# A change to a kernel

A Trainium2 kernel in raw Bass. Each change is traced through the code before it is run; then its result is given, and at the end why.

## The inputs

From the reference program:

~~~python
kernel_name = 'mk_early_fusion_d1_tok_img1024_r4_65bcc5'
~~~

The reference program's inputs, by name, type and shape:

~~~text
x: float32 [32, 1, 256, 256]
txt: float32 [32, 77, 256]
L0_attn_W_qkv: float32 [768, 256]
L0_attn_b_qkv: float32 [768]
L0_attn_W_out: float32 [256, 256]
L0_attn_b_out: float32 [256]
L0_ffn_fast_b: float32 [16, 16]
L0_ffn_w_fc: float32 [1024, 256]
L0_ffn_w_proj: float32 [256, 1024]
L0_ffn_u: float32 [1024, 16]
L0_ffn_v: float32 [16, 256]
L0_ffn_gate: float32 []
~~~

## The kernel

This version passes the check below. Parts that the changes do not touch are left out, as marked.

~~~python
from contextlib import ExitStack
import numpy as np
import concourse.bass as bass
# ... lines 4 to 9 stand in the diff
AX = mybir.AxisListType
B, IMG, TXT, D = 32, 256, 77, 256
S = IMG + TXT
P = 128
ROWS = [P, P, S - 2 * P]
NT = len(ROWS)
SP3 = NT * P
H, HD = 16, 16
HID, RANK = 1024, 16
NC = D // P
NM = HID // P
HALF = H // 2
EPS = 1e-5
Q_PARTS = [0, 0, 1, 1, 0, 2]
K_PARTS = [0, 1, 0, 1, 2, 0]
# ... lines 25 to 33 stand in the diff
    ("otok3", "prev"), ("v0", "own"), ("v1", "own"), ("v2", "own"),
    ("xt0", "next"), ("xt1", "next"), ("ont0", "prev"), ("ont1", "prev"),
    ("qk0", "next"), ("proj0", "prev"), ("proj1", "prev"),
    ("otok0", "own"), ("x2t0", "prev"), ("x2t1", "prev"), ("qk1", "next"), ("qk2", "next"),
    ("qk3", "next"), ("ffn0", "prev"), ("ffn1", "prev"), ("ffn2", "prev"), ("ffn3", "prev"),
    ("otok1", "own"), ("ffn4", "prev"), ("ffn5", "prev"), ("ffn6", "prev"), ("ffn7", "prev"),
]
# ... lines 41 to 47 stand in the diff
        return ("own", "prev", "late", "next")
    here = (("own", 0 <= it < B), ("prev", 1 <= it <= B), ("late", 2 <= it <= B + 1), ("next", it < B - 1))
    return tuple(p for p, on in here if on)
def uses_in(k, it, before=None):
    n = 0
    for name, part in USES:
        if name == before:
            break
        n += BANK_OF[name] == k and part in parts_of(it)
    return n
# ... lines 58 to 66 stand in the diff
            return ctx.enter_context(nc.sbuf_tensor(name, shape, dt))
        def psum(name):
# ... lines 69 to 82 stand in the diff
        edges = sb("edges", [P, 2, 2, IMG])
        h_new = sb("h_new", [P, NT, D])
        h_bias = sb("h_bias", [P, NT, D])
        h_old = sb("h_old", [P, NT, D])
        stats = sb("stats", [P, 2, NT, 6])
        moments = sb("moments", [P, 2, NT, 2])
# ... lines 89 to 97 stand in the diff
        v_sb = sb("v_sb", [P, NT, H, 32])
        nscore = sb("nscore", [P, 2, NT, S])
        nmax = sb("nmax", [P, 2, NT])
        probs = sb("probs", [P, 2, NT, S])
        probsT = sb("probsT", [P, RING, NT, S])
# ... lines 103 to 126 stand in the diff
        scale2 = sb("scale2", [P, NC])
        half2 = sb("half2", [P, 2, NC])
        score_ps = [psum(f"score_ps{t}") for t in range(NT)]
        turn_ps = [psum("turn_ps0"), psum("turn_ps1")]
        o_ps = psum("o_ps")
        bank = [psum(f"bank{k}") for k in range(BANKS)]
        waits_met = sem("waits_met")
        weights_loaded = sem("weights_loaded")
        pool_step = sem("pool_step")
        consts_ready = sem("consts_ready")
        rows_ready = sem("rows_ready")
        dve_step = sem("dve_step")
# ... lines 139 to 144 stand in the diff
        edges_ready = sem("edges_ready")
        edges_abs = sem("edges_abs")
        edges_sum = sem("edges_sum")
        tokens_ready = sem("tokens_ready")
        stats_done = [sem("stats1_done"), sem("stats2_done")]
        moments_done = [sem("moments1_done"), sem("moments2_done")]
        eps_added = [sem("eps1_added"), sem("eps2_added")]
        rstd_ready = [sem("rstd1_ready"), sem("rstd2_ready")]
        xn_ready = sem("xn_ready")
# ... lines 154 to 159 stand in the diff
        low_part_ready = sem("low_part_ready")
        aug_loaded = [sem("aug_loaded0"), sem("aug_loaded1")]
        scores_ready = sem("scores_ready")
        scores_taken = sem("scores_taken")
        probs_ready = sem("probs_ready")
        turned = [sem("turned0"), sem("turned1")]
        turned_taken = [sem("turned_taken0"), sem("turned_taken1")]
# ... lines 167 to 172 stand in the diff
            n = bank_uses_before(name, it)
            if not (isinstance(n, int) and n == 0):
                eng.wait_ge(drained[BANK_OF[name]], n)
        def take_wait(eng, name, it):
            eng.wait_ge(filled[BANK_OF[name]], bank_uses_before(name, it) + 1)
        def wait_alone(eng, semaphore, value):
            eng.wait_ge(semaphore, value)
            if not isinstance(value, int):
                eng.sem_inc(waits_met, 1)
        def step_taken(eng, name, it):
# ... lines 183 to 188 stand in the diff
            if isinstance(b, int) and b == 0:
                return None
            return b - 1, s - lag + H
# ... lines 192 to 201 left out
        def has(part, it):
            return part in parts_of(it)
        block = ctx.enter_context(nc.Block())
# ... lines 205 to 213 stand in the diff
                (bias_row[:, 0:D], bv), (bias_row[:, D:2 * D], bo), (bias_row[:, 2 * D:2 * D + 1], gate),
            ]
            sp.sem_inc(stored, 32)
            for dst, src in loads:
                sp.dma_start(dst, src).then_inc(weights_loaded, 16)
            sp.wait_ge(consts_ready, 1)
            def load_tokens(n):
                img = x[n, 0]
                sp.dma_start(imgA[:, :, 0:IMG], img.rearrange("(t p) c -> p t c", p=P)).then_inc(tokens_loaded, 16)
                sp.dma_start(imgB[:, 0, 0:IMG], img[1:P + 1, :]).then_inc(tokens_loaded, 16)
                sp.dma_start(imgB[0:112, 1, 0:IMG], img[P + 1:P + 113, :]).then_inc(tokens_loaded, 16)
                sp.dma_start(imgB[112:127, 1, 0:IMG], img[P + 113:IMG, :]).then_inc(tokens_loaded, 16)
                sp.dma_start(h_new[0:TXT, 2, :], txt[n]).then_inc(tokens_loaded, 16)
            def load_aug(half):
                for aug, parts, block_ in ((q_aug, Q_PARTS, half), (k_aug, K_PARTS, 2 + half)):
                    for i, part in enumerate(parts):
                        sp.dma_start(aug[HD * i:HD * (i + 1), HALF * half:HALF * (half + 1), :],
                                     qk_parts[:, part, block_, :]).then_inc(aug_loaded[half], 16)
            def body(it):
                if has("next", it):
                    if not (isinstance(it, int) and it == -1):
                        wait_alone(sp, xn_ready, it + 1)
# ... lines 236 to 243 stand in the diff
                if has("own", it):
                    wait_alone(sp, h_bias_ready, it + 1)
                    if has("prev", it):
                        step_taken(sp, "proj1", it)
                    sp.dma_start(h_old[:, :, :], h_bias[:, :, :]).then_inc(h_old_loaded, 16)
                if has("next", it):
                    wait_alone(sp, low_part_ready, it + 2)
                    if has("own", it):
                        wait_alone(sp, scores_ready, it * (NT * H) + NT * HALF)
                    load_aug(0)
                    if has("own", it):
                        wait_alone(sp, scores_ready, it * (NT * H) + NT * H)
                    load_aug(1)
            iterations(sp, body)
            sp.wait_ge(stored, 32 * (B + 1))
        @block.gpsimd
        def _(pool):
# ... lines 261 to 265 left out
            pool.memset(v_sb[:, :, :, HD + 1:32], 0.0)
            pool.memset(mhalf[:, :], -0.5).then_inc(consts_ready, 1)
            pool.memset(ident[:, :], 0.0).then_inc(pool_step, 1)
            pool.iota(dist_i, pattern=[[1, BW]], base=-2 * P, channel_multiplier=-1).then_inc(pool_step, 1)
# ... lines 270 to 276 stand in the diff
            pool.wait_ge(rows_ready, 2)
            def make_rstd(k, n):
                wait_alone(pool, moments_done[k], n + 1)
                pool.tensor_scalar(var_eps[:, k, :], moments[:, k, :, 1], EPS, None, ALU.add).then_inc(eps_added[k], 1)
                pool.wait_ge(eps_added[k], n + 1)
                pool.tensor_tensor(rstd[:, k, :], var_eps[:, k, :], mhalf[:, :], ALU.pow).then_inc(rstd_ready[k], 1)
            def squares(it, chunks):
# ... lines 284 to 291 stand in the diff
                    pool.wait_ge(tokens_loaded, nxt * 80 + 80)
                    pool.tensor_tensor(edges[:, 0, :, :], imgA[:, :, 0:IMG], imgB[:, :, 1:IMG + 1],
                                       ALU.subtract)
                    pool.tensor_tensor(edges[:, 1, :, :], imgB[:, :, 0:IMG], imgA[:, :, 1:IMG + 1],
                                       ALU.subtract).then_inc(edges_ready, 1)
                    pool.wait_ge(edges_abs, nxt + 1)
                    pool.tensor_tensor(edges[:, 0, :, :], edges[:, 0, :, :], edges[:, 1, :, :],
                                       ALU.add).then_inc(edges_sum, 1)
# ... lines 300 to 317 stand in the diff
                if has("next", it):
                    if has("own", it):
                        pool.wait_ge(h_old_loaded, it * 16 + 16)
                    pool.tensor_tensor(h_bias[:, :, :], h_new[:, :, :],
                                       bias_bc[:, 1:2, :].to_broadcast([P, NT, D]),
                                       ALU.add).then_inc(h_bias_ready, 1)
            iterations(pool, body)
# ... lines 325 to 336 stand in the diff
                act.activation(probsT[0:rows(u), h % RING, u, :], turn_ps[k][0:rows(u), 0:S],
                               ACT.Copy).then_inc(turned_taken[k], 1)
            def exps(b, h):
                for t in range(NT):
                    act.wait_ge(scores_taken, b * (NT * H) + NT * h + t + 1)
                    if t == 0 and not (isinstance(b, int) and b == 0 and h < 2):
                        two = lagged(b, h, 2)
# ... lines 344 to 346 left out
                    act.activation(probs[0:rows(t), h % 2, t, :], nscore[0:rows(t), h % 2, t, :], ACT.Exp,
                                   bias=nmax[0:rows(t), h % 2, t:t + 1], scale=-1.0).then_inc(probs_ready, 1)
            def body(it):
                nxt, prv = it + 1, it - 1
                for s in range(H):
                    two = lagged(it, s, 2)
# ... lines 353 to 360 left out
                    if s % 4 == 3 and (got := lagged(it, s, 7)) and (has("own", it) or (s == 3 and it == B)):
# ... lines 362 to 364 left out
                        if not (isinstance(b, int) and b == 0 and g == 0):
                            pb, pg = (b, g - 1) if g else (b - 1, 3)
                            take_wait(act, f"otok{pg}", pb + 1 if pg >= 2 else pb)
                        act.activation(oT[:, 0:S], o_ps[:, 0:S], ACT.Copy).then_inc(o_taken, 1)
                    if s == 1 and has("next", it):
                        act.wait_ge(edges_ready, nxt + 1)
# ... lines 371 to 390 stand in the diff
        def _(dve):
            steps = [0]
            def step(ins):
                steps[0] += 1
                ins.then_inc(dve_step, 1)
# ... lines 396 to 422 stand in the diff
                              ALU.mult).then_inc(drained[0], 1)
            for m in range(NM):
                k = m % 2
# ... lines 426 to 445 stand in the diff
                    if t == 0 and not (isinstance(b, int) and b == 0 and h < 2):
# ... lines 447 to 454 stand in the diff
                    last = dve.bn_stats(stats[:, k, t, :], src[:, t, :])
                last.then_inc(stats_done[k], 1)
                wait_alone(dve, stats_done[k], n + 1)
                for t in range(NT):
                    last = dve.bn_aggr(moments[:, k, t, :], stats[:, k, t, :])
                last.then_inc(moments_done[k], 1)
            def normalize(k, dst, src, n, ready):
                dve.wait_ge(rstd_ready[k], n + 1)
                dve.wait_ge(moments_done[k], n + 1)
                for t in range(NT):
                    last = dve.tensor_scalar(dst[:, t, :], src[:, t, :], moments[:, k, t, 0:1],
                                             rstd[:, k, t:t + 1], ALU.subtract, ALU.mult)
                last.then_inc(ready, 1)
            def head_outputs(b, g, it):
                name = f"otok{g}"
                take_wait(dve, name, it)
                k = BANK_OF[name]
                ps = bank[k][:, 0:SP3].rearrange("p (t j c) -> p t j c", t=NT, j=4)
                dve.reciprocal(recip[:, :, :], ps[:, :, :, HD]).then_inc(recip_ready, 1)
                dve.wait_ge(recip_ready, b * 4 + g + 1)
                dve.tensor_tensor(o_norm[:, :, 64 * g:64 * g + 64].rearrange("p t (j c) -> p t j c", j=4),
                                  ps[:, :, :, 0:HD],
                                  recip[:, :, :].rearrange("p t (j c) -> p t j c", c=1).to_broadcast([P, NT, 4, HD]),
                                  ALU.mult).then_inc(drained[k], 1)
            def body(it):
                nxt, prv = it + 1, it - 1
                for s in range(H):
                    if has("own", it):
                        bias_and_max(it, s, (0, 1))
                    if (two := lagged(it, s, 2)) and (has("own", it) or (s < 2 and it == B)):
# ... lines 485 to 489 left out
                        dve.tensor_copy(probsT[0:rows(1), h % RING, 1, :],
                                        turn_ps[k][0:rows(1), 0:S]).then_inc(turned_taken[k], 1)
# ... lines 492 to 495 left out
                    if s == 3 and has("next", it):
                        dve.wait_ge(tokens_ready, nxt + 1)
                        layer_norm(0, h_new, nxt)
                    if s == 4:
                        if has("prev", it):
                            head_outputs(prv, 3, it)
                        if has("own", it):
                            for t in range(NT):
                                take(f"v{t}", it, lambda ps: dve.tensor_tensor(
                                    v_sb[:, t, :, 0:HD], ps[:, 0:D].rearrange("p (h c) -> p h c", h=H),
# ... lines 506 to 514 stand in the diff
                            h_mid[:, 0:2, :].rearrange("p t d -> p (t d)"), ps[:, :],
                            h_old[:, 0:2, :].rearrange("p t d -> p (t d)"), ALU.add))
                        take("proj1", it, lambda ps: dve.tensor_tensor(h_mid[:, 2, :], ps[:, 0:D],
                                                                       h_old[:, 2, :], ALU.add))
                        step_taken(dve, "proj1", it)
                        layer_norm(1, h_mid, prv)
# ... lines 521 to 529 stand in the diff
                                step_taken(dve, f"qk{j}", it)
                            dve.tensor_copy(qk_parts[:, 0, :, :], qk[:, :, :]).then_inc(high_ready, 1)
                    if s == 12 and has("own", it):
# ... lines 533 to 552 stand in the diff
                k = m % 2
                if m >= 2:
                    pe.wait_ge(low_ready, m - 1)
# ... lines 556 to 565 stand in the diff
                    else:
                        m, c = 2 * (n - 4) + i // 2, i % 2
                        src = w2_nat[:, c, m * P:(m + 1) * P]
                    last = pe.transpose(bank[k][:, i * P:(i + 1) * P], src, ident[:, :])
                last.then_inc(filled[k], 1)
            def scores(b, h):
                for half in range(2):
                    if h == HALF * half:
                        pe.wait_ge(aug_loaded[half], b * 192 + 192)
                for t in range(NT):
                    n = NT * h + t
                    if not (isinstance(b, int) and b == 0 and h == 0):
                        pe.wait_ge(scores_taken, b * (NT * H) + n - 2)
                    pe.matmul(score_ps[t][0:rows(t), 0:S], q_aug[:, h, t * P:t * P + rows(t)], k_aug[:, h, :],
                              start=True, stop=True).then_inc(scores_ready, 1)
            def transpose_probs(b, h, tiles):
                pe.wait_ge(probs_ready, b * (NT * H) + NT * (h + 1))
                for u in tiles:
# ... lines 584 to 586 left out
                    for t in range(NT):
                        last = pe.transpose(turn_ps[k][0:rows(u), t * P:t * P + rows(t)],
                                            probs[0:rows(t), h % 2, t, u * P:u * P + rows(u)],
                                            ident[0:rows(t), 0:rows(t)])
                    last.then_inc(turned[k], 1)
            def times_v(b, g):
                for k in range(2):
                    pe.wait_ge(turned_taken[k], b * (NT * H // 2) + 6 * (g + 1))
# ... lines 595 to 599 left out
                for u in range(NT):
                    for j in range(4):
                        h = 4 * g + j
                        last = pe.matmul(o_ps[32 * j:32 * j + 32, 0:S], v_sb[0:rows(u), u, h, :],
                                         probsT[0:rows(u), h % RING, u, :], start=(u == 0), stop=(u == NT - 1))
                last.then_inc(o_ready, 1)
            def fill(name, it, fn):
                fill_wait(pe, name, it)
                k = BANK_OF[name]
                fn(bank[k]).then_inc(filled[k], 1)
            def transpose_rows(src, c):
                def fn(ps):
                    for t in range(NT):
# ... lines 613 to 621 stand in the diff
                def fn(ps):
                    for t in range(NT):
                        last = pe.transpose(ps[:, t * P:(t + 1) * P], oT[:, t * P:(t + 1) * P], ident[:, :])
                    return last
                fill(f"otok{g}", it, fn)
            def body(it):
                nxt, prv = it + 1, it - 1
                for s in range(H):
                    if has("own", it):
                        scores(it, s)
                    two = lagged(it, s, 2)
# ... lines 633 to 636 left out
                        times_v(got[0], got[1] // 4)
                    if s == 0 and has("prev", it):
                        head_outputs(prv, 2, it)
# ... lines 640 to 656 stand in the diff
                            for c in range(NC):
                                fill(f"xt{c}", it, transpose_rows(xn, c))
                        if has("prev", it):
# ... lines 660 to 662 left out
                    if s == 8:
                        if has("own", it):
                            head_outputs(it, 0, it)
                        if has("prev", it):
                            pe.wait_ge(x2_ready, it)
                            for c in range(NC):
                                fill(f"x2t{c}", it, transpose_rows(x2, c))
                    if has("next", it):
                        for j in QK_SLOTS.get(s, ()):
# ... lines 672 to 687 stand in the diff
                    if s == 12 and has("own", it):
                        head_outputs(it, 1, it)
                    if s in FFN_SLOTS and has("prev", it):
                        if s == 9:
# ... lines 692 to 699 stand in the diff
def kernel(**inputs):
    import concourse.bacc as bacc
    from concourse.bass_utils import run_bass_kernel_spmd
    a = {n: np.asarray(v) for n, v in inputs.items()}
    order = np.arange(2 * D).reshape(NQ, HALF, HD).transpose(0, 2, 1).reshape(-1)
    order = np.concatenate([order, np.arange(2 * D, 3 * D)])
    arrays = {
        "x_dram": a["x"],
# ... lines 708 to 713 stand in the diff
        "fast_bT_dram": np.ascontiguousarray(a["L0_ffn_fast_b"].T),
        "w_fc_dram": a["L0_ffn_w_fc"],
        "w_proj_dram": a["L0_ffn_w_proj"],
# ... lines 717 to 726 left out
~~~

## The check

Each version is built for the chip and then run in the instruction-level simulator with its race detector on. The run must end, and the outputs must be finite and agree with the reference within bounds. A version can fail by a data race, a semaphore race, a deadlock, NaN or inf, wrong values, a read of memory that it has not written, or a refusal by the build. The simulator fills memory that was never written with NaN and refuses most reads of bytes that still belong to an earlier tile. The race detector takes semaphore waits and drains, with what follows from them, as order. Queue order serves between TensorE's matmuls and transposes, except in the row-tile case below; on another engine it does not order a compute instruction's write after an earlier compute instruction's read, whatever the distance. It also counts as data races, when nothing orders them, two engines on one PSUM bank and 32-partition quadrant, reads included; two matmuls from different row tiles of one tiling mode into one bank and quadrant; and two Pool instructions in which different Q7 cores both read or both write the same 16 partitions, the cores being counted from each operand's start partition. A wait on an engine's compute instruction covers its earlier compute instructions. Most reads of SBUF or PSUM bytes last written under another tensor's name are refused, padding included.

## Change 1, to the kernel above

~~~diff
--- before.py
+++ after.py
@@ -4,6 +4,7 @@
 from concourse import mybir
 F32 = mybir.dt.float32
 BF16 = mybir.dt.bfloat16
+F32R = mybir.dt.float32r
 I32 = mybir.dt.int32
 ALU = mybir.AluOpType
 ACT = mybir.ActivationFunctionType
@@ -25,9 +26,11 @@
 KAUG = HD * len(Q_PARTS)
 RING = 8
 NQ = 2 * NC
+SE = S + 1
 BW = S + 2 * P
 QK_SLOTS = {6: (0,), 8: (1, 2), 9: (3,)}
 FFN_SLOTS = {9: (0, 1), 10: (2, 3), 12: (4, 5), 13: (6, 7)}
+SQUARE_SLOTS = {10: (0,), 11: (2,), 13: (4,), 14: (6,)}
 Y_SLOTS = {0: 0, 1: 1, 2: 2}
 USES = [
     ("otok2", "prev"), ("y0", "late"), ("y1", "late"), ("y2", "late"),
@@ -41,7 +44,7 @@
 BANKS = 2
 BANK_OF = {name: i % BANKS for i, (name, _) in enumerate(USES)}
 assert len(USES) % BANKS == 0
-SETUP_BANKS = [((n + 1) % BANKS, (n + 1) // BANKS) for n in range(8)]
+SETUP_BANKS = [((n + 1) % BANKS, (n + 1) // BANKS) for n in range(9)]
 LOOP_FIRST, LOOP_END = 2, B - 1
 def parts_of(it):
     if not isinstance(it, int):
@@ -58,9 +61,9 @@
 def bank_uses_before(name, it):
     k = BANK_OF[name]
     whole = it if isinstance(it, int) else LOOP_FIRST
-    n = (9 + BANKS - 1 - k) // BANKS + sum(uses_in(k, i) for i in range(-1, whole)) + uses_in(k, it, before=name)
+    n = (10 + BANKS - 1 - k) // BANKS + sum(uses_in(k, i) for i in range(-1, whole)) + uses_in(k, it, before=name)
     return n if isinstance(it, int) else (it - LOOP_FIRST) * uses_in(k, it) + n
-def early_fusion_kernel(nc, x, txt, wqkvT, bqk, bv, woT, bo, fast_bT, w_fc, w_proj, uT, v, gate, out):
+def early_fusion_kernel(nc, x, txt, wqkvT, bqk, q_scale, bv, woT, bo, fast_bT, w_fc, w_proj, uT, v, gate, out):
     ctx = ExitStack()
     with ctx:
         def sb(name, shape, dt=F32):
@@ -69,14 +72,18 @@
             return ctx.enter_context(nc.psum_tensor(name, [P, 512], F32))
         def sem(name):
             return ctx.enter_context(nc.semaphore(name))
-        wqkv_sb = sb("wqkv_sb", [P, NC, 3 * D])
-        wo_sb = sb("wo_sb", [P, NC, D])
-        w1T = sb("w1T", [P, NC, HID])
-        w2T = sb("w2T", [P, NM, D])
+        def pair(name, shape):
+            return [sb(f"{name}_{part}", shape, F32R) for part in ("high", "low")]
+        wqkv = pair("wqkv", [P, NC, 3 * D])
+        wo = pair("wo", [P, NC, D])
+        w1T = pair("w1T", [P, NC, HID])
+        w2T = sb("w2T", [P, NM, D], F32R)
+        scale2_bc = sb("scale2_bc", [P, D])
+        qscale_sb = sb("qscale_sb", [P, NC])
         bqk_sb = sb("bqk_sb", [P, NQ])
         bias_bc = sb("bias_bc", [P, 2, D])
         ident = sb("ident", [P, P])
-        dist = sb("dist", [P, H, BW])
+        dist = sb("dist", [P, BW])
         mhalf = sb("mhalf", [P, NT])
         imgA = sb("imgA", [P, 2, IMG + 1])
         imgB = sb("imgB", [P, 2, IMG + 1])
@@ -89,9 +96,8 @@
         var_eps = sb("var_eps", [P, 2, NT])
         rstd = sb("rstd", [P, 2, NT])
         xn = sb("xn", [P, NT, D])
-        xT = sb("xT", [P, NC, SP3])
+        xT = pair("xT", [P, NC, SP3])
         qk = sb("qk", [P, NQ, S])
-        rest = sb("rest", [P, NQ, S])
         qk_parts = sb("qk_parts", [P, 3, NQ, S], BF16)
         q_aug = sb("q_aug", [KAUG, H, S], BF16)
         k_aug = sb("k_aug", [KAUG, H, S], BF16)
@@ -103,24 +109,29 @@
         oT = sb("oT", [P, SP3])
         recip = sb("recip", [P, NT, 4])
         o_norm = sb("o_norm", [P, NT, D])
-        o_normT = sb("o_normT", [P, NC, SP3])
+        o_normT = pair("o_normT", [P, NC, SP3])
         h_mid = sb("h_mid", [P, NT, D])
         x2 = sb("x2", [P, NT, D])
-        x2T = sb("x2T", [P, NC, SP3])
-        act_T = sb("act_T", [P, NM, S])
+        x2T = pair("x2T", [P, NC, SP3])
+        relu_T = sb("relu_T", [P, 4, S])
+        act_T = pair("act_T", [P, NM, S])
         y_sb = x2
         flat = probsT[:, :, :, :].rearrange("p r t s -> p (r t s)")
         w1_nat = flat[:, 0:NM * D].rearrange("p (m d) -> p m d", m=NM)
         w2_nat = flat[:, NM * D:2 * NM * D].rearrange("p (c m) -> p c m", c=NC)
         t_pos = flat[:, 2 * NM * D:3 * NM * D]
-        t_neg = act_T[:, :, :].rearrange("p m s -> p (m s)")[:, 0:NM * D]
+        wqkv_raw = flat[:, 3 * NM * D:3 * NM * D + NC * 3 * D].rearrange("p (c n) -> p c n", c=NC)
+        wo_raw = nscore[:, :, :, :].rearrange("p r t s -> p (r t s)")[:, 2 * BW:2 * BW + NC * D] \
+            .rearrange("p (c n) -> p c n", c=NC)
+        t_neg = qk[:, :, :].rearrange("p j s -> p (j s)")[:, 0:HID]
+        scale2_cols = [relu_T[:, c, 0:P] for c in range(NC)]
         dist_i = nscore[:, :, :, :].rearrange("p r t s -> p (r t s)")[:, 0:BW].bitcast(I32)
         dist_f = nscore[:, :, :, :].rearrange("p r t s -> p (r t s)")[:, BW:2 * BW]
         low_uT = probs[0:RANK, :, :, :].rearrange("p r t s -> p (r t s)")[:, 0:HID]
         low_v = xn[0:RANK, 0, :]
         low_bT = xn[0:RANK, 1, 0:RANK]
         low_bv = xn[0:RANK, 2, :]
-        gate_bc = xT[:, 0, 0:1]
+        gate_bc = recip[:, 0, 0:1]
         bias_row = y_sb[0:1, :, :].rearrange("p t d -> p (t d)")[:, 0:2 * D + 1]
         scale1 = sb("scale1", [P, NM])
         half1 = sb("half1", [P, 2, NM])
@@ -139,6 +150,7 @@
         low_filled = sem("low_filled")
         low_ready = sem("low_ready")
         bias_scaled = sem("bias_scaled")
+        scale2_ready = sem("scale2_ready")
         filled = [sem(f"bank_filled{k}") for k in range(BANKS)]
         drained = [sem(f"bank_drained{k}") for k in range(BANKS)]
         tokens_loaded = sem("tokens_loaded")
@@ -154,6 +166,7 @@
         x2_ready = sem("x2_ready")
         h_bias_ready = sem("h_bias_ready")
         h_old_loaded = sem("h_old_loaded")
+        xT_high = sem("xT_high")
         high_ready = sem("high_ready")
         rest_ready = sem("rest_ready")
         middle_ready = sem("middle_ready")
@@ -167,6 +180,11 @@
         o_ready = sem("o_ready")
         o_taken = sem("o_taken")
         recip_ready = sem("recip_ready")
+        o_normT_high = sem("o_normT_high")
+        x2T_high = sem("x2T_high")
+        squared = sem("squared")
+        square_high = sem("square_high")
+        y_summed = sem("y_summed")
         squares_ready = sem("squares_ready")
         stored = sem("stored")
         def fill_wait(eng, name, it):
@@ -183,6 +201,8 @@
             wait_alone(eng, drained[BANK_OF[name]], bank_uses_before(name, it) + 1)
         def rows(t):
             return ROWS[t]
+        def slope(h):
+            return float(np.power(np.float32(2.0), np.float32(-8.0 * h / H)))
         def lagged(b, s, lag):
             if s >= lag:
                 return b, s - lag
@@ -205,9 +225,9 @@
         @block.sync
         def _(sp):
             loads = [
-                (wqkv_sb[:, :, :], wqkvT.rearrange("(c p) n -> p c n", p=P)),
-                (wo_sb[:, :, :], woT.rearrange("(c p) n -> p c n", p=P)),
-                (bqk_sb[:, :], bqk),
+                (wqkv_raw, wqkvT.rearrange("(c p) n -> p c n", p=P)),
+                (wo_raw, woT.rearrange("(c p) n -> p c n", p=P)),
+                (bqk_sb[:, :], bqk), (qscale_sb[:, :], q_scale),
                 (w1_nat, w_fc.rearrange("(m p) d -> p m d", p=P)),
                 (w2_nat, w_proj.rearrange("(c p) m -> p c m", p=P)),
                 (low_uT, uT), (low_v, v), (low_bT, fast_bT),
@@ -236,8 +256,7 @@
                         wait_alone(sp, h_bias_ready, it + 1)
                     load_tokens(it + 1)
                 if has("late", it):
-                    for t in range(NT):
-                        step_taken(sp, f"y{t}", it)
+                    wait_alone(sp, y_summed, it - 1)
                     sp.dma_start(out[it - 2, 0:2 * P, :].rearrange("(t p) d -> p t d", p=P),
                                  y_sb[:, 0:2, :]).then_inc(stored, 16)
                     sp.dma_start(out[it - 2, 2 * P:S, :], y_sb[0:TXT, 2, :]).then_inc(stored, 16)
@@ -270,7 +289,7 @@
             pool.wait_ge(pool_step, 2)
             pool.affine_select(out=ident[:, :], in_=ident[:, :], compare_op=ALU.not_equal, fill=1.0,
                                base=0, pattern=[[-1, P]], channel_multiplier=1).then_inc(consts_ready, 1)
-            pool.wait_ge(weights_loaded, 16 * 11)
+            pool.wait_ge(weights_loaded, 16 * 12)
             pool.partition_broadcast(bias_bc[:, :, :].rearrange("p a d -> p (a d)"), bias_row[:, 0:2 * D],
                                      channels=P).then_inc(rows_ready, 1)
             pool.partition_broadcast(gate_bc, bias_row[:, 2 * D:2 * D + 1], channels=P).then_inc(rows_ready, 1)
@@ -284,8 +303,11 @@
                 for m in chunks:
                     step_taken(pool, f"ffn{m}", it)
                     step_taken(pool, f"ffn{m + 1}", it)
-                    pool.tensor_tensor(act_T[:, m:m + 2, :], act_T[:, m:m + 2, :], act_T[:, m:m + 2, :],
-                                       ALU.mult).then_inc(squares_ready, 1)
+                    two = relu_T[:, m % 4:m % 4 + 2, :]
+                    pool.tensor_tensor(two, two, two, ALU.mult).then_inc(squared, 1)
+                    pool.wait_ge(square_high, (it - 1) * 4 + m // 2 + 1)
+                    pool.tensor_tensor(act_T[1][:, m:m + 2, :], two, act_T[0][:, m:m + 2, :].bitcast(F32),
+                                       ALU.subtract).then_inc(squares_ready, 1)
             def body(it):
                 nxt = it + 1
                 if has("next", it):
@@ -300,18 +322,23 @@
                     wait_alone(pool, edges_sum, nxt + 1)
                     pool.tensor_scalar(h_new[:, 0:2, :], edges[:, 0, :, :], 0.0, 1.0, ALU.max,
                                        ALU.min).then_inc(tokens_ready, 1)
+                if has("late", it):
+                    for t in range(NT):
+                        step_taken(pool, f"y{t}", it)
+                    pool.tensor_tensor(y_sb[:, :, :], y_sb[:, :, :], h_mid[:, :, :], ALU.add).then_inc(y_summed, 1)
+                if has("next", it):
                     make_rstd(0, nxt)
                 if has("prev", it):
                     make_rstd(1, it - 1)
                 if has("next", it):
                     pool.wait_ge(high_ready, nxt + 1)
-                    pool.tensor_tensor(rest[:, :, :], qk[:, :, :], qk_parts[:, 0, :, :],
+                    pool.tensor_tensor(qk[:, :, :], qk[:, :, :], qk_parts[:, 0, :, :],
                                        ALU.subtract).then_inc(rest_ready, 1)
                 if has("prev", it):
                     squares(it, (0, 2))
                 if has("next", it):
                     pool.wait_ge(middle_ready, nxt + 1)
-                    pool.tensor_tensor(qk_parts[:, 2, :, :], rest[:, :, :], qk_parts[:, 1, :, :],
+                    pool.tensor_tensor(qk_parts[:, 2, :, :], qk[:, :, :], qk_parts[:, 1, :, :],
                                        ALU.subtract).then_inc(low_part_ready, 1)
                 if has("prev", it):
                     squares(it, (4, 6))
@@ -325,12 +352,14 @@
         @block.scalar
         def _(act):
             act.wait_ge(consts_ready, 2)
-            act.wait_ge(weights_loaded, 16 * 11)
             def take(name, it, dst, rows_=P, **how):
                 take_wait(act, name, it)
                 k = BANK_OF[name]
                 act.activation(dst, bank[k][0:rows_, 0:dst.shape[-1]], how.pop("func", ACT.Copy),
                                **how).then_inc(drained[k], 1)
+            def take_high(name, it, dst, high):
+                take_wait(act, name, it)
+                act.activation(dst, bank[BANK_OF[name]][:, 0:SP3], ACT.Copy).then_inc(high, 1)
             def take_turned(b, h, u):
                 k, n = turn(b, h, u)
                 act.wait_ge(turned[k], n)
@@ -371,20 +400,24 @@
                         act.activation(edges[:, :, :, :], edges[:, :, :, :], ACT.Abs).then_inc(edges_abs, 1)
                     if s == 5 and has("next", it):
                         for c in range(NC):
-                            take(f"xt{c}", it, xT[:, c, :])
+                            take_high(f"xt{c}", it, xT[0][:, c, :], xT_high)
+                    if s == 5 and has("prev", it):
+                        for c in range(NC):
+                            take_high(f"ont{c}", it, o_normT[0][:, c, :], o_normT_high)
                     if s == 8 and has("prev", it):
                         for c in range(NC):
-                            take(f"x2t{c}", it, x2T[:, c, :])
+                            take_high(f"x2t{c}", it, x2T[0][:, c, :], x2T_high)
                     if has("next", it):
                         for j in QK_SLOTS.get(s, ()):
                             take(f"qk{j}", it, qk[:, j, :], func=ACT.Identity, bias=bqk_sb[:, j:j + 1],
-                                 scale=HD ** -0.5 if j < NC else 1.0)
+                                 scale=qscale_sb[:, j:j + 1] if j < NC else 1.0)
                     if s in FFN_SLOTS and has("prev", it):
                         m = FFN_SLOTS[s][0]
-                        take(f"ffn{m}", it, act_T[:, m, :], func=ACT.Relu)
+                        if not (isinstance(it, int) and it == 1 and m < 4):
+                            act.wait_ge(squares_ready, (it - 1) * 4 + m // 2 - 1)
+                        take(f"ffn{m}", it, relu_T[:, m % 4, :], func=ACT.Relu)
                     if turning:
                         take_turned(b2, h2, 2)
-            act.activation(bqk_sb[:, 0:NC], bqk_sb[:, 0:NC], ACT.Copy, scale=HD ** -0.5).then_inc(bias_scaled, 1)
             act.wait_ge(bias_scaled, 1)
             iterations(act, body)
         @block.vector
@@ -396,27 +429,34 @@
                 dve.wait_ge(dve_step, steps[0])
             dve.wait_ge(pool_step, 2)
             step(dve.tensor_copy(dist_f, dist_i))
-            step(dve.tensor_scalar(dist_i.bitcast(F32), dist_f, -1.0, None, ALU.mult))
-            step(dve.tensor_tensor(dist_f, dist_f, dist_i.bitcast(F32), ALU.max))
-            for h in range(H):
-                slope = float(np.power(np.float32(2.0), np.float32(-8.0 * h / H)))
-                step(dve.tensor_scalar(dist[:, h, :], dist_f, -slope, None, ALU.mult))
-            dve.wait_ge(weights_loaded, 16 * 11)
+            step(dve.tensor_scalar(dist[:, :], dist_f, -1.0, None, ALU.mult))
+            step(dve.tensor_tensor(dist[:, :], dist_f, dist[:, :], ALU.min))
+            def split(parts, src, where):
+                step(dve.tensor_copy(parts[0][where], src))
+                return dve.tensor_tensor(parts[1][where], src, parts[0][where].bitcast(F32), ALU.subtract)
+            dve.wait_ge(weights_loaded, 16 * 12)
+            dve.tensor_tensor(bqk_sb[:, 0:NC], bqk_sb[:, 0:NC], qscale_sb[:, :], ALU.mult).then_inc(bias_scaled, 1)
+            everything = (slice(None), slice(None), slice(None))
+            step(split(wqkv, wqkv_raw, everything))
+            step(split(wo, wo_raw, everything))
             for w, n, width, scale, half in ((w1_nat, NM, D, scale1, half1), (w2_nat, NC, HID, scale2, half2)):
                 step(dve.tensor_reduce(scale[:, :], w, AX.X, ALU.add, apply_absolute_value=True))
                 step(dve.tensor_scalar(scale[:, :], scale[:, :], 1.0 / width, 1e-5, ALU.mult, ALU.max))
-                step(dve.tensor_scalar(half[:, 0, :], scale[:, :], 0.5, None, ALU.mult))
+                dve.tensor_scalar(half[:, 0, :], scale[:, :], 0.5, None, ALU.mult)
                 step(dve.tensor_scalar(half[:, 1, :], scale[:, :], -0.5, None, ALU.mult))
                 pos = t_pos.rearrange("p (n w) -> p n w", n=n)
-                neg = t_neg.rearrange("p (n w) -> p n w", n=n)
                 for i in range(n):
-                    step(dve.tensor_scalar(pos[:, i, :], w[:, i, :], half[:, 0, i:i + 1], None, ALU.is_gt))
-                    step(dve.tensor_scalar(neg[:, i, :], w[:, i, :], half[:, 1, i:i + 1], None, ALU.is_lt))
-                step(dve.tensor_tensor(pos, pos, neg, ALU.subtract))
-                step(dve.tensor_tensor(pos, pos, w, ALU.subtract))
-                step(dve.tensor_tensor(w, w, pos, ALU.add))
+                    neg = t_neg[:, (i % (HID // width)) * width:(i % (HID // width) + 1) * width]
+                    dve.tensor_scalar(pos[:, i, :], w[:, i, :], half[:, 0, i:i + 1], None, ALU.is_gt)
+                    step(dve.tensor_scalar(neg, w[:, i, :], half[:, 1, i:i + 1], None, ALU.is_lt))
+                    step(dve.tensor_tensor(pos[:, i, :] if w is w1_nat else w[:, i, :], pos[:, i, :], neg,
+                                           ALU.subtract))
+                if w is w1_nat:
+                    step(dve.tensor_tensor(pos, pos, w, ALU.subtract))
+                    step(dve.tensor_tensor(w, w, pos, ALU.add))
             for c in range(NC):
-                step(dve.tensor_scalar(w2_nat[:, c, :], w2_nat[:, c, :], scale2[:, c:c + 1], None, ALU.mult))
+                last = dve.tensor_copy(scale2_cols[c], scale2[:, c:c + 1].to_broadcast([P, P]))
+            last.then_inc(scale2_ready, 1)
             dve.wait_ge(rows_ready, 2)
             dve.wait_ge(filled[0], 1)
             dve.tensor_scalar(low_bv, bank[0][0:RANK, 0:D], gate_bc[0:RANK, :], None,
@@ -426,20 +466,28 @@
                 dve.wait_ge(low_filled, m + 1)
                 dve.scalar_tensor_tensor(out=w1_nat[:, m, :], in0=w1_nat[:, m, :], scalar=scale1[:, m:m + 1],
                                          in1=turn_ps[k][:, 0:D], op0=ALU.mult, op1=ALU.add).then_inc(low_ready, 1)
-            for n in range(8):
+            for n in range(9):
                 k, use = SETUP_BANKS[n]
                 dve.wait_ge(filled[k], use + 1)
                 if n < 4:
                     c, m = n // 2, 4 * (n % 2)
-                    dst = w1T[:, c, m * P:(m + 4) * P]
+                    last = split(w1T, bank[k][:, :], (slice(None), c, slice(m * P, (m + 4) * P)))
+                elif n < 8:
+                    m = 2 * (n - 4)
+                    last = dve.tensor_copy(w2T[:, m:m + 2, :].rearrange("p m d -> p (m d)"), bank[k][:, :])
                 else:
-                    m = 2 * (n - 4)
-                    dst = w2T[:, m:m + 2, :].rearrange("p m d -> p (m d)")
-                dve.tensor_copy(dst, bank[k][:, :]).then_inc(drained[k], 1)
+                    last = dve.tensor_copy(scale2_bc[:, :], bank[k][:, 0:D])
+                last.then_inc(drained[k], 1)
             def take(name, it, fn):
                 take_wait(dve, name, it)
                 k = BANK_OF[name]
                 fn(bank[k]).then_inc(drained[k], 1)
+            def take_low(name, it, parts, c, high, n):
+                take_wait(dve, name, it)
+                wait_alone(dve, high, n)
+                k = BANK_OF[name]
+                dve.tensor_tensor(parts[1][:, c, :], bank[k][:, 0:SP3], parts[0][:, c, :].bitcast(F32),
+                                  ALU.subtract).then_inc(drained[k], 1)
             def bias_and_max(b, h, tiles):
                 for t in tiles:
                     wait_alone(dve, scores_ready, b * (NT * H) + NT * h + t + 1)
@@ -447,8 +495,8 @@
                         wait_alone(dve, probs_ready, b * (NT * H) + NT * (h - 1))
                     dve.tensor_tensor_reduce(nscore[0:rows(t), h % 2, t, :],
                                              score_ps[t][0:rows(t), 0:S],
-                                             dist[0:rows(t), h, (2 - t) * P:(2 - t) * P + S],
-                                             -1.0, 3.0e38, ALU.add, ALU.min,
+                                             dist[0:rows(t), (2 - t) * P:(2 - t) * P + S],
+                                             -slope(h), 3.0e38, ALU.add, ALU.min,
                                              nmax[0:rows(t), h % 2, t:t + 1]).then_inc(scores_taken, 1)
             def layer_norm(k, src, n):
                 for t in range(NT):
@@ -506,9 +554,17 @@
                                     bias_bc[:, 0, :].rearrange("p (h c) -> p h c", h=H), ALU.add))
                         if has("next", it):
                             normalize(0, xn, h_new, nxt, xn_ready)
+                    if s == 5 and has("next", it):
+                        for c in range(NC):
+                            take_low(f"xt{c}", it, xT, c, xT_high, nxt * NC + c + 1)
                     if s == 5 and has("prev", it):
                         for c in range(NC):
-                            take(f"ont{c}", it, lambda ps: dve.tensor_copy(o_normT[:, c, :], ps[:, 0:SP3]))
+                            take_low(f"ont{c}", it, o_normT, c, o_normT_high, prv * NC + c + 1)
+                    if s == 8 and has("prev", it):
+                        if has("own", it):
+                            head_outputs(it, 0, it)
+                        for c in range(NC):
+                            take_low(f"x2t{c}", it, x2T, c, x2T_high, prv * NC + c + 1)
                     if s == 6 and has("prev", it):
                         dve.wait_ge(h_old_loaded, it * 16)
                         take("proj0", it, lambda ps: dve.tensor_tensor(
@@ -521,9 +577,8 @@
                     if s == 7 and has("prev", it):
                         dve.wait_ge(stored, it * 32)
                         normalize(1, x2, h_mid, prv, x2_ready)
-                    if s == 8:
-                        if has("own", it):
-                            head_outputs(it, 0, it)
+                    if s == 8 and has("own", it) and not has("prev", it):
+                        head_outputs(it, 0, it)
                     if s == 10:
                         if has("next", it):
                             for j in range(NQ):
@@ -533,20 +588,27 @@
                         head_outputs(it, 1, it)
                     if s in FFN_SLOTS and has("prev", it):
                         m = FFN_SLOTS[s][1]
-                        take(f"ffn{m}", it, lambda ps: dve.tensor_scalar(act_T[:, m, :], ps[:, 0:S], 0.0, None,
+                        if not (isinstance(it, int) and it == 1 and m < 4):
+                            dve.wait_ge(squares_ready, (it - 1) * 4 + m // 2 - 1)
+                        take(f"ffn{m}", it, lambda ps: dve.tensor_scalar(relu_T[:, m % 4, :], ps[:, 0:S], 0.0, None,
                                                                          ALU.max))
+                    if s in SQUARE_SLOTS and has("prev", it):
+                        for m in SQUARE_SLOTS[s]:
+                            dve.wait_ge(squared, prv * 4 + m // 2 + 1)
+                            dve.tensor_copy(act_T[0][:, m:m + 2, :], relu_T[:, m % 4:m % 4 + 2, :]).then_inc(
+                                square_high, 1)
                     if s == 11 and has("next", it):
                         dve.wait_ge(rest_ready, nxt + 1)
-                        dve.tensor_copy(qk_parts[:, 1, :, :], rest[:, :, :]).then_inc(middle_ready, 1)
+                        dve.tensor_copy(qk_parts[:, 1, :, :], qk[:, :, :]).then_inc(middle_ready, 1)
                     if s in Y_SLOTS and has("late", it):
                         t = Y_SLOTS[s]
                         take(f"y{t}", it, lambda ps: dve.tensor_tensor(
-                            y_sb[0:rows(t), t, :], ps[0:rows(t), 0:D], h_mid[0:rows(t), t, :], ALU.add))
+                            y_sb[0:rows(t), t, :], ps[0:rows(t), 0:D], scale2_bc[0:rows(t), :], ALU.mult))
             iterations(dve, body)
         @block.tensor
         def _(pe):
             pe.wait_ge(consts_ready, 2)
-            pe.wait_ge(weights_loaded, 16 * 11)
+            pe.wait_ge(weights_loaded, 16 * 12)
             pe.matmul(bank[0][0:RANK, 0:D], low_bT, low_v, start=True, stop=True).then_inc(filled[0], 1)
             pe.wait_ge(drained[0], 1)
             for m in range(NM):
@@ -556,10 +618,17 @@
                 pe.matmul(turn_ps[k][:, 0:D], low_uT[:, m * P:(m + 1) * P], low_bv, start=True,
                           stop=True).then_inc(low_filled, 1)
             pe.wait_ge(low_ready, NM)
-            for n in range(8):
+            pe.wait_ge(scale2_ready, 1)
+            for n in range(9):
                 k, use = SETUP_BANKS[n]
                 if use:
                     pe.wait_ge(drained[k], use)
+                if n == 8:
+                    for c in range(NC):
+                        last = pe.matmul(bank[k][:, c * P:(c + 1) * P], scale2_cols[c], ident[:, :],
+                                         start=True, stop=True)
+                    last.then_inc(filled[k], 1)
+                    break
                 for i in range(4):
                     if n < 4:
                         src = w1_nat[:, 4 * (n % 2) + i, (n // 2) * P:(n // 2 + 1) * P]
@@ -613,9 +682,11 @@
                         last = pe.transpose(ps[:, t * P:(t + 1) * P], src[:, t, c * P:(c + 1) * P], ident[:, :])
                     return last
                 return fn
-            def sum_over_chunks(dst, lhs, rhs, n=NC):
+            def split_product(dst, lhs, rhs, n=NC, products=((0, 0), (0, 1), (1, 0))):
                 for c in range(n):
-                    last = pe.matmul(dst, lhs(c), rhs(c), start=(c == 0), stop=(c == n - 1))
+                    for a, b in products:
+                        last = pe.matmul(dst, lhs(a, c), rhs(b, c), start=(c == 0 and (a, b) == products[0]),
+                                         stop=(c == n - 1 and (a, b) == products[-1]))
                 return last
             def head_outputs(b, g, it):
                 pe.wait_ge(o_taken, b * 4 + g + 1)
@@ -640,17 +711,17 @@
                     if s in Y_SLOTS and has("late", it):
                         t = Y_SLOTS[s]
                         pe.wait_ge(squares_ready, (it - 1) * (NM // 2))
-                        fill(f"y{t}", it, lambda ps: sum_over_chunks(
-                            ps[0:rows(t), 0:D], lambda m: act_T[:, m, t * P:t * P + rows(t)],
-                            lambda m: w2T[:, m, :], n=NM))
+                        fill(f"y{t}", it, lambda ps: split_product(
+                            ps[0:rows(t), 0:D], lambda a, m: act_T[a][:, m, t * P:t * P + rows(t)],
+                            lambda b, m: w2T[:, m, :], n=NM, products=((0, 0), (1, 0))))
                     if s == 4:
                         if has("prev", it):
                             head_outputs(prv, 3, it)
                         if has("own", it):
                             for t in range(NT):
-                                fill(f"v{t}", it, lambda ps: sum_over_chunks(
-                                    ps[:, 0:D], lambda c: xT[:, c, t * P:(t + 1) * P],
-                                    lambda c: wqkv_sb[:, c, 2 * D:3 * D]))
+                                fill(f"v{t}", it, lambda ps: split_product(
+                                    ps[:, 0:D], lambda a, c: xT[a][:, c, t * P:(t + 1) * P],
+                                    lambda b, c: wqkv[b][:, c, 2 * D:3 * D]))
                     if s == 5:
                         if has("next", it):
                             pe.wait_ge(xn_ready, nxt + 1)
@@ -672,16 +743,17 @@
                             if j == 0:
                                 for c in range(NC):
                                     step_taken(pe, f"xt{c}", it)
-                            fill(f"qk{j}", it, lambda ps: sum_over_chunks(
-                                ps[:, 0:S], lambda c: wqkv_sb[:, c, j * P:(j + 1) * P], lambda c: xT[:, c, 0:S]))
+                            fill(f"qk{j}", it, lambda ps: split_product(
+                                ps[:, 0:SE], lambda a, c: wqkv[a][:, c, j * P:(j + 1) * P],
+                                lambda b, c: xT[b][:, c, 0:SE]))
                     if s == 6 and has("prev", it):
                         for c in range(NC):
                             step_taken(pe, f"ont{c}", it)
                         def proj(ps, tiles):
                             for i, t in enumerate(tiles):
-                                last = sum_over_chunks(ps[:, i * D:(i + 1) * D],
-                                                       lambda c: o_normT[:, c, t * P:(t + 1) * P],
-                                                       lambda c: wo_sb[:, c, :])
+                                last = split_product(ps[:, i * D:(i + 1) * D],
+                                                     lambda a, c: o_normT[a][:, c, t * P:(t + 1) * P],
+                                                     lambda b, c: wo[b][:, c, :])
                             return last
                         fill("proj0", it, lambda ps: proj(ps, (0, 1)))
                         fill("proj1", it, lambda ps: proj(ps, (2,)))
@@ -692,8 +764,9 @@
                             for c in range(NC):
                                 step_taken(pe, f"x2t{c}", it)
                         for m in FFN_SLOTS[s]:
-                            fill(f"ffn{m}", it, lambda ps: sum_over_chunks(
-                                ps[:, 0:S], lambda c: w1T[:, c, m * P:(m + 1) * P], lambda c: x2T[:, c, 0:S]))
+                            fill(f"ffn{m}", it, lambda ps: split_product(
+                                ps[:, 0:SE], lambda a, c: w1T[a][:, c, m * P:(m + 1) * P],
+                                lambda b, c: x2T[b][:, c, 0:SE]))
                     if turning:
                         transpose_probs(*two, (2,))
             iterations(pe, body)
@@ -708,6 +781,8 @@
         "txt_dram": a["txt"],
         "wqkvT_dram": np.ascontiguousarray(a["L0_attn_W_qkv"][order].T),
         "bqk_dram": np.ascontiguousarray(a["L0_attn_b_qkv"][order[:2 * D]].reshape(NQ, P).T),
+        "q_scale_dram": np.array([[HD ** -0.5 / 2.0 ** (-8.0 * (HALF * j + p % HALF) / H) for j in range(NC)]
+                                  for p in range(P)], np.float32),
         "bv_dram": np.ascontiguousarray(a["L0_attn_b_qkv"][2 * D:].reshape(1, D)),
         "woT_dram": np.ascontiguousarray(a["L0_attn_W_out"].T),
         "bo_dram": np.ascontiguousarray(a["L0_attn_b_out"].reshape(1, D)),
~~~

### Trace

1. Inventory, in diff order.
- Names: F32R, `SE = 334`, `SQUARE_SLOTS`.
- Setup fills 8 → 9, and the base in `bank_uses_before` 9 → 10.
- SBUF: high/low pairs replace `wqkv_sb`, `wo_sb`, `w1T`, `xT`, `o_normT`, `x2T`, `act_T`. New: `scale2_bc`, `qscale_sb`, `relu_T`. `dist` shrinks and `rest` goes.
- Aliases: `wqkv_raw`, `wo_raw`, `t_neg`, `scale2_cols`, `gate_bc`.
- New semaphores: `scale2_ready`, `xT_high`, `o_normT_high`, `x2T_high`, `squared`, `square_high`, `y_summed`.
- SP: 12 weight loads; the store waits on `y_summed`.
- Pool: split squares, the sum of `y_sb` and `h_mid`, in-place rest in `qk`.
- ACT: `take_high`, relu into `relu_T`, bias scaling removed.
- DVE: setup splits, `take_low`, `square_high` copies, y scaled from PSUM.
- PE: `split_product`, the ninth setup fill, width SE.
- Host: `q_scale_dram`.

2. Does SBUF still fit? Bytes per partition for the large tensors: wqkv 12288, wo 4096, w1T 16384, w2T 8192, scale2_bc 1024, ident 512, dist 2356, bias_bc 2048, images 4112, edges 4096, three h tensors 9216, xn 3072, xT 6144, qk 5328, qk_parts 7992, both aug 21312, v_sb 6144, nscore and probs 15984, probsT 31968, oT 1536, o_norm 3072, o_normT 6144, h_mid 3072, x2 3072, x2T 6144, relu_T 5328, act_T 21312. These give 211948. The small tensors add 468, making 212416. Rounding each to 32 bytes would add about 288, making 212704. The usable space is about 208 KiB, so the total fits narrowly.

3. Alias bounds. `flat` has 8*3*333 = 7992 elements and `wqkv_raw` ends at 6144+1536 = 7680. `nscore` has 1998 and `wo_raw` ends at 1178+512 = 1690. `t_neg` takes 1024 of 1332. `gate_bc` in `recip` is read by DVE for `low_bv`; DVE's later `low_filled` wait depends on PE waiting for `drained[0]`, so that read precedes any reciprocal. All stay inside one tensor name.

4. Setup fills. `SETUP_BANKS[8] = (1, 4)`, so PE waits `drained[1] >= 4`, met by n = 0, 2, 4, 6. Bank 0 has the low product plus n = 1, 3, 5, 7, which is 5 uses; bank 1 also has 5. The formula gives (11-k)//2 = 5 for both. Counts agree.

5. Setup on DVE. `half[:, 0]` is written without its own step, but the next `step` waits on a later instruction and covers it. The shared `neg` slice is rewritten only after the stepped subtract. The w2 branch puts pos-neg straight into `w`, ternary values exact in F32R, and `scale2_bc` restores the scale: scale2_cols.T @ ident gives `scale2[n]` on every row. ACT lost its `weights_loaded` wait, yet `bias_scaled` comes from DVE after its own `>= 192`, closing that.

6. Score arithmetic. `dist` is now -|d| and the reduce multiplies by `-slope(h)`. With q scaled by HD**-0.5/slope, the result is -(score - slope|d|), as before. The row order d*8+h makes `p % HALF` the right head.

7. High/low takes. ACT copies the bank and bumps `high`; DVE waits `take_wait` and `high`, then subtracts and bumps `drained`. For batch n, chunk c, the target n*2+c+1 is exact. The two engines never overlap on the bank, and PE refills only after `drained`.

8. `relu_T` has four slots. For m=0 at `it`, the wait is `(it-1)*4 - 1`, equal to (it-2)*4+3, the previous batch's m=4 square. For m=4 it is (it-1)*4+1, this batch's m=0 square. Pool reaches that increment only after `square_high`, so DVE's copy is covered too.

9. Can this cycle? At s=10 DVE issues `high_ready` first, then waits `squared`. Pool takes rest, then square 0. At s=11 DVE copies m=2 before the middle part, matching Pool's order. m=7 at s=13 needs `squares_ready` +2, available after s=11. On Pool, the y sum needs DVE's s=2 work, and DVE's s=3 needs `tokens_ready`, issued earlier. No cycle appears.

10. New reader of `h_mid`. The y sum formerly ran wholly on DVE; now Pool runs `pool.tensor_tensor(y_sb[:, :, :], y_sb[:, :, :], h_mid[:, :, :], ALU.add).then_inc(y_summed, 1)` when `late`. DVE overwrites `h_mid` at s=6 under `prev`, through `take("proj0", ...)`. Which wait orders that write after Pool's read?

11. Middle trip, it=10. Pool's next instructions are `make_rstd(0, nxt)`, and DVE's `normalize(0, ...)` at s=4 waits `rstd_ready[0] >= 12`. That wait covers the earlier Pool sum, so s=6 is ordered.

12. Trip it=31. `late` and `prev` are on and `next` is off (31 < 31 is false). Pool performs the sum, then `make_rstd(1, 30)`, whose `moments_done` itself comes after the new `h_mid`. DVE skips `normalize(0)`. Its remaining waits before the write:
- `filled` for otok3, v0..2, ont0, ont1, proj0;
- `o_normT_high` from ACT;
- `h_old_loaded >= 496`, the DMA of SP's trip 30, which follows `y_summed >= 29`, whereas trip 31's sum is number 30.

PE's `squares_ready` and `aug_loaded` waits likewise reach back only to trip 30. `dve.wait_ge(stored, it * 32)`, the one that does follow `y_summed >= 30`, stands at s=7, after the `h_mid` write. No printed edge orders it.

13. Trip it=32 repeats the fault. `h_old_loaded >= 512` comes from SP's trip 31, after sum 30, while the Pool read concerned is sum 31. Trip 33 has no `prev`, hence no write. Left-out DVE lines near s=3 concern the turning and score work; nothing printed suggests a Pool wait there.

14. `y_sb` itself: DVE's x2 write at s=7 waits on `stored`, which follows SP's `y_summed` wait, so that buffer is covered. SE columns: column 333 of `xT` and `x2T` comes from `ps[:, 0:SP3]`, all written by the transposes. The even width suits F32R, though the Trainium skill does not state such a rule.

15. Weighing. The remaining doubts are the narrow SBUF total and F32R operand rules, neither showing a fault. The missing order between Pool's read of `h_mid` and DVE's rewrite in trips 31 and 32 holds on every schedule by the wait structure, however far apart in time. The expected failure is a data race on `h_mid`.

Verdict before the run: it fails with a data race (chance of passing: 12 in 100).

### Result

The version failed with a data race.

~~~text
RaceCondition: Single-core race (core 0)
WRITE(h_mid) without proper synchronization with prior op READ(h_mid) which is Pool instruction #637, but this WRITE is only synchronized with Pool instructions through #635.
Prior Instruction I-491 :  PL TensorTensor wait:S[bank_drained1]>=463 out=[dt.float32@x2_set:[[768, 128], [1, 768]]] in=[dt.float32@x2_set:[[768, 128], [1, 768]], dt.float32@h_mid_set:[[768, 128], [1, 768]]] op=AluOpType.add  update:S[y_summed]++1
Current Instruction I-3026 : DVE TensorTensor wait:S[bank_filled1]>=467 out=[dt.float32@h_mid_set:[[768, 128], [1, 512]]] in=[dt.float32@bank1_set:[[512, 128], [1, 512]], dt.float32@h_old_set:[[768, 128], [1, 512]]] op=AluOpType.add  update:S[bank_drained1]++1
~~~

## Trying a fix

Steps 10 and 12 found it: Pool #637, the sum behind `bank_drained1` >= 463, is trip 31's read of `h_mid`; the DVE write behind `bank_filled1` >= 467 is that trip's proj0, ordered only through Pool #635. DVE needs `y_summed >= it - 1` before proj0; this also mends trip 32.

~~~diff
--- before.py
+++ after.py
@@ -568,4 +568,6 @@
                     if s == 6 and has("prev", it):
                         dve.wait_ge(h_old_loaded, it * 16)
+                        if has("late", it):
+                            dve.wait_ge(y_summed, it - 1)
                         take("proj0", it, lambda ps: dve.tensor_tensor(
                             h_mid[:, 0:2, :].rearrange("p t d -> p (t d)"), ps[:, :],
~~~

Trip 2 makes the first sum, so trip `it` brings `y_summed` to `it - 1`, and the wait covers that trip's read before both projection writes. Pool's sum needs only DVE's takes up to s=2, so no cycle arises; trip 1 has no late part and skips the wait. No memory is added. What remains is a fault in trips 32 or 33 that this race hid, or an accuracy bound not yet reached. Chance of passing: 86 in 100.

The patched version passed the check.

The pass confirms order and values in the simulator; the patched version was not run on a chip. The patch cures the fault and gives up no part of the change. In trips 2 to 30 the wait repeats order that `rstd_ready[0]` already gives. The forecast says the sum "needs only DVE's takes up to s=2"; with `next` on, Pool also waits earlier for `edges_abs`, which ACT raises at s=1. No cycle follows.

## Why change 1 failed

The rule that decides the case comes from the check and its message: queue order on one engine does not reach another, so a wait must stand between a read and another engine's overwrite.

Before the change the read was DVE's own and raised `drained`. PE waited for that before it filled the bank again, and DVE waited for `filled` before it wrote.

The Trainium skill, on its page "Trainium Architecture — The Big Picture", calls unsynchronised concurrent access to the same memory a real hazard, so a chip could add the new `h_mid` into y. That is not run.

The trace in hindsight. The verdict was right. Step 12 decided it, with step 10 asking the question: the remaining waits reach back only to sum 29, and the message falls in the trip that the step names. Step 13's race in trip 32 was not reached by the failing run; the patched version covers it with `y_summed >= 31`. That step also set aside left-out DVE lines as unlikely to hold a Pool wait, which the message bears out for trip 31. Step 12's list of DVE's remaining waits is not complete: among others it leaves out `filled` for y0 to y2, and `scores_ready` and `probs_ready` in `bias_and_max`. None of these follows trip 31's sum in the printed code, so the step's conclusion stands. Step 2 recounts to 211948 + 468 = 212416 bytes. The pass settles, for the simulator and the build, the doubts on SBUF space and on F32R operands; on a chip neither was run.

To carry over. When a read moves to another engine, find the wait that orders the next overwrite after it. Recheck it in the last trips, where a conditional stage such as `next` drops out and takes its waits along.
